# A change to a kernel

A Trainium2 kernel in Tile for eight cores. Each change is traced through the code before it is run; then its result is given, and at the end why.

## The inputs

From the reference program:

~~~python
kernel_name = 'mk_adj_preln_d4_adj_r2_604ab9'
~~~

The reference program's inputs, by name, type and shape, before any split over the cores:

~~~text
x: bfloat16 [4096, 128]
adj: bfloat16 [4096, 4096]
L0_gnn_W: bfloat16 [128, 128]
L0_gnn_b: bfloat16 [128]
L0_gnn_gamma: bfloat16 [128]
L0_gnn_beta: bfloat16 [128]
L1_gnn_W: bfloat16 [128, 128]
L1_gnn_b: bfloat16 [128]
L2_gnn_W: bfloat16 [128, 128]
L2_gnn_B: bfloat16 [128]
L2_gnn_mu: bfloat16 [1]
L2_gnn_sigma: bfloat16 [1]
L3_gnn_weight: bfloat16 [128, 128]
L3_gnn_bias: bfloat16 [128]
~~~

## The kernel

This version passes the check below.

~~~python
import math
from contextlib import ExitStack
import concourse.bass as bass
from concourse import mybir
BF = mybir.dt.bfloat16
F32 = mybir.dt.float32
ACT = mybir.ActivationFunctionType
ALU = mybir.AluOpType
AX = mybir.AxisListType
def input_shard_spec():
    a = ("core_a", "core_b", "hbm")
    return {"x": (a, None), "adj": (a, None)}
def kernel(tc, ins, outs):
    nc = tc.nc
    adj, out = ins["adj"], outs[0]
    G = [list(range(8))]
    with ExitStack() as es:
        pool = es.enter_context(tc.sbuf_pool(name="sb", bufs=1))
        st = es.enter_context(tc.sbuf_pool(name="st", bufs=3))
        ps = es.enter_context(tc.psum_pool(name="ps", bufs=2))
        def T(shape, dt, name, tag=None):
            return pool.tile(shape, dt, name=name, tag=tag or name)
        xn = T([128, 4, 128], BF, "xn")
        nc.sync.dma_start(out=xn[:], in_=ins["x"][:, :].rearrange("(p t) f -> p t f", t=4))
        W = [T([128, 128], BF, n) for n in ["L0_gnn_W", "L1_gnn_W", "L2_gnn_W", "L3_gnn_weight"]]
        nc.scalar.dma_start(out=W[0][:], in_=ins["L0_gnn_W"][:, :])
        b0 = T([128, 128], BF, "b0")
        nc.scalar.dma_start(out=b0[:], in_=bass.AP(ins["L0_gnn_b"], 0, [[0, 128], [1, 128]]))
        nc.scalar.preload_act_table_set("natural_log_exp_and_others")
        raw = [[T([128, 1024], BF, f"raw{t}{c}") for c in range(4)] for t in range(4)]
        adjv = adj[:, :].rearrange("(p t) c -> t p c", t=4)
        for t in range(4):
            for c in range(4):
                nc.sync.dma_start(out=raw[t][c][:], in_=adjv[t][:, c * 1024:(c + 1) * 1024])
        B2 = T([128, 128], BF, "B2")
        musg = T([128, 2], BF, "musg")
        cols = T([128, 3], BF, "cols")
        b3 = T([1, 128], BF, "b3")
        nc.sync.dma_start(out=musg[:, 0:1], in_=bass.AP(ins["L2_gnn_mu"], 0, [[0, 128], [1, 1]]))
        nc.sync.dma_start(out=musg[:, 1:2], in_=bass.AP(ins["L2_gnn_sigma"], 0, [[0, 128], [1, 1]]))
        for k, n in enumerate(["L0_gnn_gamma", "L0_gnn_beta", "L1_gnn_b"]):
            nc.sync.dma_start(out=cols[:, k:k + 1], in_=bass.AP(ins[n], 0, [[1, 128], [1, 1]]))
        for k, n in enumerate(["L1_gnn_W", "L2_gnn_W", "L3_gnn_weight"]):
            nc.sync.dma_start(out=W[k + 1][:], in_=ins[n][:, :])
        nc.sync.dma_start(out=B2[:], in_=bass.AP(ins["L2_gnn_B"], 0, [[0, 128], [1, 128]]))
        nc.sync.dma_start(out=b3[:], in_=bass.AP(ins["L3_gnn_bias"], 0, [[128, 1], [1, 128]]))
        pid = nc.vector.partition_id()
        wz = T([128, 512], BF, "wz")
        nc.vector.memset(wz[:], 0.0)
        ident = T([128, 128], BF, "ident")
        nc.gpsimd.memset(ident[:], 1.0)
        nc.gpsimd.affine_select(out=ident[:], in_=ident[:], pattern=[[-1, 128]], compare_op=ALU.is_equal,
                                fill=0.0, base=0, channel_multiplier=1)
        odiv = T([128, 1], BF, "odiv")
        nc.gpsimd.memset(odiv[:], 1.0 / 128)
        mhalf = T([128, 4], F32, "mhalf")
        nc.gpsimd.memset(mhalf[:], -0.5)
        tiny = T([128, 1], F32, "tiny")
        nc.gpsimd.memset(tiny[:], 1e-12)
        ones = T([128, 128], BF, "ones")
        nc.gpsimd.memset(ones[:], 1.0)
        cen = T([128, 128], BF, "cen")
        nc.vector.tensor_scalar(cen[:], ident[:], -1.0 / 128, None, ALU.add)
        nid = T([128, 128], BF, "nid")
        nc.vector.tensor_scalar(nid[:], ident[:], -1.0, 1.0, ALU.mult, ALU.add)
        bid = T([128, 128], BF, "bid")
        nc.vector.tensor_scalar(bid[:], ident[:], 1e30, None, ALU.mult)
        at = [T([128, 32, 128], BF, f"at{b}") for b in range(4)]
        S = [T([128, 32, 128], BF, f"S{b}") for b in range(4)]
        bnst = T([128, 4, 6], F32, "bnst")
        bnall = T([128, 8, 24], F32, "bnall")
        ev0 = [e[:, h] for e in [T([128, 2, 8, 128], BF, f"ev0{h}", tag=f"evo{h}") for h in range(2)] for h in range(2)]
        def bcst(cc, s, dst, src):
            inc = cc.remote_dma_broadcast_einops(dst, src, remote_sem=s, repeat="R p f -> S p R f")
            cc.wait_inc(s, inc, acquire=[dst])
        def blk(b):
            return slice(b * 128, (b + 1) * 128)
        class Plan:
            now, act, aq, late = 0.0, 0.0, [], []
        P = Plan()
        P.aq, P.late = [], []
        def later(t, fn):
            P.late.append((t, len(P.late), fn))
        def flush(t):
            while True:
                due = [e for e in P.late if e[0] <= t]
                if due:
                    e = min(due)
                    P.late[P.late.index(e)] = (1e9, e[1], None)
                    e[2]()
                    continue
                if P.aq and max(P.act, P.aq[0][0]()) <= t:
                    ready, cost, fn = P.aq.pop(0)
                    P.act = max(P.act, ready()) + cost
                    fn(P.act)
                    continue
                break
        def until(ok):
            t = P.now
            while not ok():
                t += 0.1
                flush(t)
        def step(dt):
            P.now += dt
            flush(P.now)
        xT = T([128, 512], BF, "xT")
        res = [xT]
        def ln_blk(b, Wl, emit, tag="m", onact=False, cent=None):
            lnp = ps.tile([128, 512], F32, name="lnp", tag=tag, bufs=1 if tag[0] == "a" else 2)
            xs = st.tile([128, 128], BF, name="xs")
            sq = st.tile([128, 128], BF, name="sq")
            hh = st.tile([128, 128], BF, name="hh")
            rst = st.tile([128, 1], F32, name="rst")
            rr = list(res)
            cc_ = lnp[:, 0:128]
            def p0():
                if cent is not None:
                    del rr[:2]
                for k, r in enumerate(rr):
                    nc.tensor.matmul(lnp[:, 0:128], lhsT=cen[:], rhs=r[:, blk(b)], start=k == 0, stop=k == len(rr) - 1)
            def p1():
                if onact:
                    nc.scalar.activation(sq[:], cc_, ACT.Square)
                    nc.scalar.activation(hh[:], cc_, ACT.Relu)
                    return
                if cent is None:
                    nc.vector.tensor_copy(xs[:], cc_)
                else:
                    nc.vector.tensor_tensor(xs[:], cc_, cent[:, blk(b)], ALU.add)
                nc.vector.tensor_tensor(sq[:], xs[:], xs[:], ALU.mult)
                nc.vector.tensor_scalar(hh[:], xs[:], 0.0, None, ALU.max)
            def p2():
                nc.tensor.matmul(lnp[:, 256:257], lhsT=sq[:], rhs=odiv[:], start=True, stop=True)
                nc.tensor.matmul(lnp[:, 128:256], lhsT=hh[:], rhs=Wl[:], start=True, stop=True)
            def p3():
                nc.vector.tensor_scalar(rst[:], lnp[:, 256:257], 1e-5, None, ALU.add)
                nc.gpsimd.tensor_tensor(rst[:], rst[:], mhalf[:, 0:1], ALU.pow)
            def p4():
                emit(lnp[:, 128:256], rst)
            return p0, p1, p2, p3, p4
        es.enter_context(tc.manual_schedule(engines={mybir.EngineType.PE, mybir.EngineType.DVE,
                                                     mybir.EngineType.Activation, mybir.EngineType.Pool}))
        colf = T([128, 3], F32, "colf")
        hb1 = T([128, 1], F32, "hb1")
        msf = T([128, 2], F32, "msf")
        gc = T([128, 4], F32, "gc")
        gd = T([128, 3], F32, "gd")
        def consts():
            g = nc.gpsimd
            nc.vector.reciprocal(msf[:], musg[:])
            g.tensor_copy(colf[:], cols[:])
            g.tensor_scalar(hb1[:], colf[:, 2:3], 0.5, None, ALU.mult)
            g.tensor_scalar(gd[:, 0:1], msf[:, 1:2], 0.5 ** 0.5, None, ALU.mult)
            g.tensor_scalar(gc[:, 1:2], msf[:, 0:1], 2.0, None, ALU.mult)
            g.tensor_scalar(gc[:, 2:3], gd[:, 0:1], -1.0, gd[:, 0:1], ALU.mult, ALU.mult)
            g.tensor_scalar(gc[:, 3:4], gc[:, 2:3], msf[:, 0:1], msf[:, 0:1], ALU.mult, ALU.mult)
            g.tensor_scalar(gd[:, 2:3], gc[:, 3:4], math.log(2 / math.pi ** 0.5), None, ALU.add)
            g.tensor_scalar(gd[:, 1:2], gd[:, 0:1], -1.0, msf[:, 0:1], ALU.mult, ALU.mult)
        PB = [0, 2, 3, 1]
        u = [T([128, 4096], F32, f"u{b}") for b in range(4)]
        flat = [[m[b][:].rearrange("p a b -> p (a b)") for b in range(4)] for m in (at, S)]
        def bmask(b, h):
            sl = slice(h * 2048, h * 2048 + 2048)
            nc.vector.tensor_scalar(flat[1][b][:, sl], flat[0][b][:, sl], 0.5, 1e30, ALU.is_ge, ALU.mult)
            if h == 0:
                return
            d = flat[1][b][:, bass.ds(pid * 512 + b * 128, 128)]
            nc.vector.tensor_tensor(d, d, bid[:], ALU.add)
        def mhalf_(b, h):
            sl = slice(h * 2048, h * 2048 + 2048)
            nc.vector.tensor_scalar(flat[1][b][:, sl], flat[0][b][:, sl], 0.5, None, ALU.is_lt)
        def mask(b, done=False):
            if not done:
                nc.vector.tensor_scalar(flat[1][b][:], flat[0][b][:], 0.5, None, ALU.is_lt)
            d = flat[1][b][:, bass.ds(pid * 512 + b * 128, 128)]
            nc.vector.tensor_tensor(d, d, nid[:], ALU.mult)
        def pre(h, n=1, eng=nc.gpsimd):
            sl = slice(h * 256, (h + n) * 256)
            s_ = flat[1][PB[3]][:, sl]
            eng.tensor_tensor(s_, s_, flat[0][PB[3]][:, sl], ALU.mult)
        def lnop(k, n=2):
            nc.scalar.activation(chunk(u, k, n), chunk(flat[1 if k >= 12 else 0], k, n), ACT.Ln, bias=tiny[:])
        CH = 1024
        nmul = [0] * 16
        def chunk(m, k, n=1):
            b, c = PB[k // 4], k % 4
            return m[b][:, c * CH:(c + n) * CH]
        def ebuf(k, n=1):
            b, c = PB[k // 4], k % 4
            v = u[b][:].bitcast(BF).rearrange("p (c h x) -> p c h x", c=4, h=2)
            return v[:, c:c + n, 0, :]
        seen = set()
        def uop(k, n=2):
            seen.update(("u", k + i) for i in range(n))
            x = chunk(u, k, n)
            nc.scalar.activation(x, x, ACT.Exp, scale=-1.0)
        def qop(k):
            assert ("u", k) in seen
            seen.add(("q", k))
            x = chunk(u, k)
            nc.vector.scalar_tensor_tensor(x, x, gc[:, 1:2], x, ALU.subtract, ALU.mult)
        def eop(k, n=2, gauss=False):
            assert all(("u" if gauss else "q", k + i) in seen for i in range(n)), k
            seen.update(("e", k + i) for i in range(n))
            x = chunk(u, k, n).rearrange("p (c x) -> p c x", c=n)
            y = ebuf(k, n)
            if k < 4 or k >= 12:
                y = chunk(flat[1], k, n).rearrange("p (c x) -> p c x", c=n)
                for i in range(n):
                    nmul[k + i] = 2
            if gauss:
                nc.scalar.activation(y, x, ACT.Derivative_Erf, scale=gd[:, 0:1], bias=gd[:, 1:2])
            else:
                nc.scalar.activation(y, x, ACT.Exp, scale=gc[:, 2:3], bias=gd[:, 2:3])
        def mul(k):
            assert ("e", k) in seen, k
            s_ = chunk(flat[1], k)
            nc.vector.tensor_tensor(s_, s_, ebuf(k)[:, 0, :], ALU.mult)
            nmul[k] = 2
        def badd(k, h):
            assert ("q", k) in seen, k
            sl = slice(h * 512, h * 512 + 512)
            x = chunk(u, k)[:, sl]
            nc.gpsimd.tensor_tensor(x, x, chunk(flat[1], k)[:, sl], ALU.add)
        def pmul(k, h, eng=nc.gpsimd):
            assert ("e", k) in seen, k
            s_ = chunk(flat[1], k)[:, h * 512:(h + 1) * 512]
            eng.tensor_tensor(s_, s_, ebuf(k)[:, 0, h * 512:(h + 1) * 512], ALU.mult)
            nmul[k] += 1
        dn = T([128, 4], F32, "dn")
        d3 = T([128, 4], F32, "d3")
        d3m = T([128, 4], F32, "d3m")
        s0n = T([128, 4, 128], F32, "s0n")
        mine0 = [T([128, 128], BF, f"mine0{b}") for b in range(4)]
        dbc = T([128, 512], F32, "dbc")
        y0 = T([128, 512], F32, "y0")
        with tc.collective(replica_groups=G, shared_outs=ev0 + [bnall[:]], sems=5) as cc:
            def warm(n, tag="acc3"):
                wp = ps.tile([128, 512], F32, name="wp", tag=tag, bufs=1 if tag[0] == "a" else 2)
                for _ in range(n):
                    nc.tensor.matmul(wp[:], lhsT=wz[:, 0:128], rhs=wz[:], start=True, stop=True)
            warm(6)
            xps = ps.tile([128, 512], BF, name="xps", tag="m")
            for t in range(4):
                nc.tensor.transpose(xps[:, blk(t)], xn[:, t, :], ident[:])
            nc.vector.tensor_copy(xT[:], xps[:])
            warm(2)
            lx = ps.tile([128, 512], F32, name="lnp", tag="m")
            nc.tensor.matmul(lx[:], lhsT=cen[:], rhs=xT[:], start=True, stop=True)
            sq0 = T([128, 512], BF, "sq0", tag="r1")
            hh0 = T([128, 512], BF, "hh0", tag="r2")
            rst0 = T([128, 4], F32, "rst0")
            nc.scalar.activation(sq0[:], lx[:], ACT.Square)
            nc.scalar.activation(hh0[:], lx[:], ACT.Relu)
            def tchunk(b, c):
                n = b * 4 + c
                tp = ps.tile([128, 8, 128], BF, name="tp", tag="m" if n >= 5 and n % 3 == 2 else "tp")
                for k in range(8):
                    rr, q = k // 4, k % 4
                    nc.tensor.transpose(tp[:, k, :], raw[b][c][:, rr * 512 + q:(rr + 1) * 512:4], ident[:])
                nc.vector.tensor_copy(at[b][:, c * 8:(c + 1) * 8, :], tp[:])
            def rchunk(b, c):
                for k in range(c * 8, c * 8 + 8):
                    nc.tensor.matmul(rsps[:, b:b + 1], lhsT=at[b][:, k, :], rhs=ones[:, 0:1], start=k == 0, stop=k == 31)
            def rsum(b):
                nc.vector.tensor_scalar(dn[:, b:b + 1], rsps[:, b:b + 1], 1e-6, None, ALU.add)
                nc.gpsimd.tensor_tensor(dn[:, b:b + 1], dn[:, b:b + 1], mhalf[:, 0:1], ALU.pow)
            def rsend(b):
                nc.vector.tensor_scalar(mine0[b][:], s0n[:, b, :], dn[:, b:b + 1], None, ALU.mult)
                bcst(cc, cc.sems[b], ev0[b], mine0[b][:])
            def rdiag(b):
                nc.gpsimd.tensor_scalar(dg[:, blk(b)], ident[:], dn[:, b:b + 1], None, ALU.mult)
                nc.gpsimd.tensor_copy(dhi[:, blk(b)], dg[:, blk(b)])
                nc.gpsimd.tensor_tensor(dlo[:, blk(b)], dg[:, blk(b)], dhi[:, blk(b)], ALU.subtract)
            def rdbc(b):
                nc.tensor.matmul(dps[:, blk(b)], lhsT=ones[:], rhs=dhi[:, blk(b)], start=True, stop=False)
                nc.tensor.matmul(dps[:, blk(b)], lhsT=ones[:], rhs=dlo[:, blk(b)], start=False, stop=True)
            def rd3():
                nc.vector.tensor_scalar(d3[:], rsps[:, 0:4], 1.0, 1e-30, ALU.add, ALU.max)
                nc.vector.tensor_scalar(d3m[:], rsps[:, 0:4], 1.0, 0.0, ALU.add, ALU.is_gt)
            acc = {}
            def unit0(q, b):
                if q == 0:
                    acc[b] = ps.tile([128, 128], F32, name=f"acc{b}", bufs=1)
                for r in range(8):
                    nc.tensor.matmul(acc[b][:], lhsT=ev0[q][:, r, :], rhs=at[b][:, r * 4 + q, :],
                                     start=q == 0 and r == 0, stop=q == 3 and r == 7)
            tchunk(0, 0)
            lnop(0, 1)
            warm(1)
            pv0 = ps.tile([128, 512], F32, name="lnp", tag="m")
            for b in range(4):
                nc.tensor.matmul(pv0[:, b:b + 1], lhsT=sq0[:, blk(b)], rhs=odiv[:], start=True, stop=True)
            nc.vector.tensor_scalar(rst0[:], pv0[:, 0:4], 1e-5, None, ALU.add)
            nc.gpsimd.tensor_tensor(rst0[:], rst0[:], mhalf[:], ALU.pow)
            pw0 = ps.tile([128, 512], F32, name="lnp", tag="m")
            for b in range(4):
                nc.tensor.matmul(pw0[:, blk(b)], lhsT=hh0[:, blk(b)], rhs=W[0][:], start=True, stop=True)
            rsps = ps.tile([128, 512], F32, name="lnp", tag="m")
            dps = ps.tile([128, 512], F32, name="dps", tag="acc3", bufs=1)
            dg = T([128, 512], F32, "dg", tag="rn")
            dhi = T([128, 512], BF, "dhi")
            dlo = T([128, 512], BF, "dlo")
            sops = {12: [lambda: lnop(4)], 13: [lambda: lnop(6), lambda: uop(4), lambda: uop(6)],
                    17: [lambda: lnop(8), lambda: lnop(10), lambda: uop(8), lambda: uop(10)]}
            units = {15: [(0, 0)], 17: [(0, 1), (0, 2), (1, 0), (1, 1)]}
            for k in range(1, 18):
                b, c = divmod(k, 4)
                if k < 16:
                    tchunk(b, c)
                if k == 1:
                    for j in range(4):
                        nc.scalar.activation(s0n[:, j, :], pw0[:, blk(j)], ACT.Copy, scale=rst0[:, j:j + 1])
                        nc.gpsimd.tensor_tensor(s0n[:, j, :], s0n[:, j, :], b0[:], ALU.add)
                    lnop(1, 1)
                if k == 3:
                    lnop(2)
                    uop(0)
                    uop(2)
                b2, c2 = divmod(k - 2, 4)
                if k >= 2:
                    rchunk(b2, c2)
                    if c2 == 3:
                        rsum(b2)
                    if c2 == 0 and b2 > 0:
                        rsend(b2 - 1)
                    if c2 == 1 and 0 < b2 < 3:
                        rdiag(b2 - 1)
                    if c2 == 3 and 0 < b2 < 3:
                        rdbc(b2 - 1)
                for e in units.get(k, []):
                    unit0(*e)
                for fn in sops.get(k, []):
                    fn()
            bmask(PB[0], 0)
            rsend(3)
            mask(PB[3])
            rdiag(2)
            rdiag(3)
            bmask(PB[0], 1)
            consts()
            for h in range(5):
                pre(h)
            for e in [(1, 2), (2, 0), (2, 1)]:
                unit0(*e)
            rdbc(2)
            unit0(2, 2)
            nc.vector.tensor_copy(dbc[:, 0:384], dps[:, 0:384])
            rd3()
            pre(8, 8, nc.vector)
            dps = ps.tile([128, 512], F32, name="lnp", tag="m")
            rdbc(3)
            nc.vector.tensor_copy(dbc[:, 384:512], dps[:, 384:512])
            mask(2)
            for q in range(3):
                unit0(q, 3)
            for b in range(4):
                unit0(3, b)
            for b in range(4):
                nc.vector.tensor_tensor(y0[:, blk(b)], acc[b][:], dbc[:, blk(b)], ALU.mult)
                if b > 0:
                    nc.vector.bn_stats(bnst[:, b - 1, :], y0[:, blk(b - 1)])
            nc.vector.bn_stats(bnst[:, 3, :], y0[:, blk(3)])
            bcst(cc, cc.sems[4], bnall[:], bnst[:].rearrange("p a b -> p (a b)"))
            pre(5)
            pre(6)
            mhalf_(3, 0)
        ACTS = [(-0.8, "u", 12, 1), (5.35, "u", 13, 1), (6.4, "u", 14, 1), (6.45, "u", 15, 1), (8.6, "e", 0, 2), (8.65, "e", 2, 2),
                (13.9, "e", 4, 1), (15.0, "e", 5, 1), (15.1, "e", 6, 1), (17.1, "g", 7, 1),
                (18.61, "g", 8, 2), (18.615, "g", 10, 2), (18.63, "g", 12, 2), (18.64, "g", 14, 2)]
        for t, o, k, n in ACTS:
            later(t, {"u": lambda k=k, n=n: uop(k, n), "e": lambda k=k, n=n: eop(k, n),
                      "g": lambda k=k, n=n: eop(k, n, True)}[o])
        later(17.05, lambda: nc.scalar.preload_act_table_set("erf_derivative"))
        for k, t in enumerate([-0.1, 0.0, 1.2, 2.4, 6.5, 9.8, 11.0]):
            later(t, lambda k=k: qop(k))
        for k in range(4):
            for h in range(2):
                later([0.1, 0.2, 1.3, 2.5][k], lambda k=k, h=h: badd(k, h))
        for k, t in zip((4, 5, 7, 8, 9, 10), [15.6, 18.26, 19.5, 20.0, 20.05, 21.7]):
            later(t, lambda k=k: mul(k))
        for h in range(2):
            later([18.27, 19.52][h], lambda h=h: pmul(6, h, (nc.gpsimd, nc.vector)[h]))
        later(21.75, lambda: pmul(11, 0))
        later(21.8, lambda: pmul(11, 1, nc.vector))
        later(4.0, lambda: nc.gpsimd.tensor_tensor(d3[:], d3[:], mhalf[:], ALU.pow))
        later(9.5, lambda: mhalf_(3, 1))
        later(10.2, lambda: mask(3, True))
        later(10.3, lambda: nc.vector.tensor_tensor(d3[:], d3[:], d3m[:], ALU.mult))
        ev = [[T([128, 8, 128], BF, f"ev{l}{q}", tag=f"raw{l}{q}") for q in range(4)] for l in range(4)]
        ev4 = [T([128, 8, 2, 128], BF, f"ev4{h}", tag=f"evo{h}") for h in range(2)]
        mine = [[T([128, 128], BF, f"mine{l}{b}") for b in range(4)] for l in range(5)]
        with tc.collective(replica_groups=G, shared_outs=[e[:] for l in ev for e in l] + [e[:] for e in ev4], sems=20) as cc:
            sent = set()
            def send(l, b):
                sent.add((l, b))
                bcst(cc, cc.sems[l * 4 + b], ev[l][b][:], mine[l][b][:])
            ORDER = [(0, 0), (0, 1), (1, 0), (1, 1), (2, 0), (2, 1), (0, 2), (1, 2),
                     (3, 0), (3, 1), (2, 2), (3, 2), (0, 3), (1, 3), (2, 3), (3, 3)]
            UNIT = 0.53
            def agg(l, M, done):
                acc = [ps.tile([128, 128], F32, name=f"acc{b}", bufs=1) for b in range(4)]
                for q, b in ORDER:
                    until(lambda: (l, q) in sent )
                    for r in range(8):
                        nc.tensor.matmul(acc[b][:], lhsT=ev[l][q][:, r, :], rhs=M[b][:, r * 4 + q, :],
                                         start=q == 0 and r == 0, stop=q == 3 and r == 7)
                    step(UNIT)
                    if q == 3:
                        done(b, acc[b])
            r0 = T([128, 512], BF, "r0")
            r1 = T([128, 512], BF, "r1")
            c4 = ps.tile([128, 512], F32, name="c4", tag="m")
            c4s = T([128, 512], F32, "c4s")
            pr = ps.tile([128, 512], F32, name="pr", tag="m")
            rn = T([128, 4, 128], F32, "rn")
            nc.tensor.matmul(c4[:], lhsT=cen[:], rhs=xT[:], start=True, stop=False)
            nc.tensor.matmul(pr[:], lhsT=ones[0:1, :], rhs=b3[:].rearrange("o (a f) -> o a f", a=1).to_broadcast([1, 4, 128]), start=True, stop=False)
            def e_res(r, bs):
                for b in bs:
                    nc.tensor.matmul(pr[:, blk(b)], lhsT=r[:, blk(b)], rhs=ident[:], start=False, stop=r is r1 and b == 3)
            e_res(xT, range(4))
            warm(9)
            later(17.0, lambda: (e_res(r1, range(3)), warm(2, "acc1")))
            later(18.5, lambda: e_res(r1, [3]))
            later(21.85, lambda: nc.vector.tensor_copy(rn[:].rearrange("p a b -> p (a b)"), pr[:]))
            mv = T([128, 2], F32, "mv")
            nc.vector.bn_aggr(mv[:], bnall[:].rearrange("p a b -> p (a b)"))
            ab = T([128, 2], F32, "ab")
            nc.vector.tensor_scalar(ab[:, 0:1], mv[:, 1:2], 1e-5, None, ALU.add)
            nc.gpsimd.tensor_tensor(ab[:, 0:1], ab[:, 0:1], mhalf[:, 0:1], ALU.pow)
            pre(7)
            nc.vector.tensor_tensor(ab[:, 0:1], ab[:, 0:1], colf[:, 0:1], ALU.mult)
            nm = T([128, 1], F32, "nm")
            nc.vector.tensor_scalar(nm[:], mv[:, 0:1], -1.0, None, ALU.mult)
            nc.vector.scalar_tensor_tensor(ab[:, 1:2], nm[:], ab[:, 0:1], colf[:, 1:2], ALU.mult, ALU.add)
            res.append(r0)
            def scaled(l, b):
                def emit(pw, rst):
                    nc.vector.tensor_scalar(mine[l][b][:], pw, rst[:], None, ALU.mult)
                    send(l, b)
                return emit
            def relu_bn(b):
                if b % 2 == 0:
                    nc.scalar.activation(r0[:, blk(b)], y0[:, blk(b)], ACT.Relu, bias=ab[:, 1:2], scale=ab[:, 0:1])
                    return
                t0 = st.tile([128, 128], F32, name="t0")
                nc.vector.tensor_scalar(t0[:], y0[:, blk(b)], ab[:, 0:1], ab[:, 1:2], ALU.mult, ALU.add)
                nc.vector.tensor_scalar(r0[:, blk(b)], t0[:], 0.0, None, ALU.max)
            parts = [ln_blk(b, W[1], scaled(0, b), f"acc{b}" if b < 2 else "tp", True) for b in range(4)]
            relu_bn(0)
            relu_bn(1)
            parts[0][0]()
            parts[1][0]()
            parts[0][1]()
            relu_bn(2)
            relu_bn(3)
            warm(1)
            parts[0][2]()
            parts[0][3]()
            parts[1][1]()
            parts[2][0]()
            parts[1][2]()
            parts[1][3]()
            parts[3][0]()
            warm(1)
            parts[2][1]()
            parts[0][4]()
            parts[2][2]()
            parts[2][3]()
            warm(1)
            parts[3][1]()
            parts[1][4]()
            parts[3][2]()
            parts[3][3]()
            parts[2][4]()
            parts[3][4]()
            nc.tensor.matmul(c4[:], lhsT=cen[:], rhs=r0[:], start=False, stop=True)
            e_res(r0, range(4))
            warm(1)
            lnop(12)
            lnop(14)
            later(10.0, lambda: nc.vector.tensor_copy(c4s[:], c4[:]))
            nc.scalar.preload_act_table_set("exp_and_others")
            P.now = 0.0
            flush(P.now)
            def at_time(t):
                P.now = max(P.now, t)
                flush(P.now)
            def silu(dst, a):
                th = st.tile([128, 128], F32, name="th")
                nc.scalar.activation(th[:], a[:], ACT.Tanh, bias=hb1[:], scale=0.5)
                zb = st.tile([128, 128], F32, name="zb")
                nc.vector.tensor_scalar(zb[:], a[:], colf[:, 2:3], 0.5, ALU.add, ALU.mult)
                nc.vector.scalar_tensor_tensor(dst, th[:], 1.0, zb[:], ALU.add, ALU.mult)
            x1 = T([128, 512], BF, "x1")
            def l1a(b, a):
                silu(x1[:, blk(b)], a)
                def rest():
                    pw = ps.tile([128, 128], F32, name="pw", tag="tp")
                    nc.tensor.matmul(pw[:], lhsT=x1[:, blk(b)], rhs=W[1][:], start=True, stop=True)
                    nc.vector.tensor_copy(mine[1][b][:], pw[:])
                    send(1, b)
                later(P.now + (1.0 if b == 1 else 1.2), rest)
            agg(0, at, l1a)
            res.append(r1)
            def chain(b, Wl, emit, t, tag="m", d=(0.0, 0.2, 0.7, 0.8, 1.6), onact=False, cent=None):
                for p, dt in zip(ln_blk(b, Wl, emit, tag, onact, cent), d):
                    later(t + dt, p)
            def l1b(b, a):
                silu(r1[:, blk(b)], a)
                def emit(pw, rst):
                    nc.vector.scalar_tensor_tensor(mine[2][b][:], pw, rst[:], B2[:], ALU.mult, ALU.add)
                    send(2, b)
                t, d = [(0.75, (0.0, 0.02, 1.0, 1.05, 1.95)), (0.62, (0.0, 0.02, 1.1, 1.15, 1.7)),
                        (1.16, (0.0, 0.02, 0.9, 0.91, 1.1)), (0.3, (0.0, 0.02, 0.94, 0.95, 2.14))][b]
                chain(b, W[2], emit, P.now + t, "m" if b == 1 else "tp", d)
            agg(1, at, l1b)
            r2 = T([128, 512], BF, "r2")
            res.append(r2)
            def l2(b, a):
                nc.vector.tensor_scalar(r2[:, blk(b)], a[:], math.pi ** 0.5 / 2, None, ALU.mult)
                def emit(pw, rst):
                    nc.vector.tensor_scalar(mine[3][b][:], pw, rst[:], d3[:, b:b + 1], ALU.mult, ALU.mult)
                    send(3, b)
                chain(b, W[3], emit, P.now + 0.5, "tp", cent=c4s, d=(0.0, 0.2, 1.05, 1.1, 2.0))
            acc = [ps.tile([128, 128], F32, name=f"acc{b}", bufs=1) for b in range(4)]
            rdone = set()
            def resid(b):
                rdone.add(b)
                pr2 = ps.tile([128, 128], F32, name="pr2", tag="m")
                nc.tensor.matmul(pr2[:], lhsT=r2[:, blk(b)], rhs=ident[:], start=True, stop=True)
                nc.vector.tensor_tensor(rn[:, b, :], pr2[:], rn[:, b, :], ALU.add)
            outv = out[:, :].rearrange("(r p h b) f -> h p r (b f)", r=8, h=2, b=2, p=128)
            po = {}
            def l2unit(js, b, first, last):
                until(lambda: all((2, q) in sent for q in {j % 4 for j in js}) and all(nmul[4 * PB.index(b) + c] == 2 for c in {j // 8 for j in js}))
                for n, j in enumerate(js):
                    nc.tensor.matmul(acc[b][:], lhsT=ev[2][j % 4][:, j // 4, :], rhs=S[b][:, j, :],
                                     start=first and n == 0, stop=last and n == 7)
                step(UNIT)
                if last:
                    l2(b, acc[b])
                    later(P.now + 2.5, lambda: resid(b))
            def l3unit(q, b):
                until(lambda: (3, q) in sent)
                if q == PB[0]:
                    po[b] = ps.tile([128, 128], F32, name=f"po{b}", tag=f"acc{b}", bufs=1)
                if q == PB[3]:
                    nc.tensor.matmul(po[b][:], lhsT=ident[:], rhs=mine[3][b][:], start=False, stop=False)
                for r in range(8):
                    nc.tensor.matmul(po[b][:], lhsT=at[b][:, r * 4 + q, :], rhs=ev[3][q][:, r, :],
                                     start=q == PB[0] and r == 0, stop=q == PB[3] and r == 7)
                step(UNIT)
                if q == PB[3]:
                    until(lambda: b in rdone)
                    nc.vector.scalar_tensor_tensor(mine[4][b][:], po[b][:], d3[:, b:b + 1], rn[:, b, :], ALU.mult, ALU.add)
                    bcst(cc, cc.sems[16 + b], ev4[b // 2][:, :, b % 2, :], mine[4][b][:])
                    if b % 2:
                        nc.sync.dma_start(out=outv[b // 2], in_=ev4[b // 2][:].rearrange("p r b f -> p r (b f)"))
            def qj(q):
                return [r * 4 + q for r in range(8)]
            at_time(17.9)
            l2unit(qj(0), PB[0], True, False)
            at_time(18.25)
            l2unit(qj(1), PB[0], False, False)
            at_time(18.95)
            warm(3, "m")
            l2unit(qj(2), PB[0], False, False)
            warm(1, "m")
            at_time(20.1)
            l2unit(qj(0), PB[1], True, False)
            l2unit(qj(3), PB[0], False, True)
            for q in range(1, 4):
                l2unit(qj(q), PB[1], False, q == 3)
            for h in range(4):
                l2unit(range(h * 8, h * 8 + 8), PB[2], h == 0, h == 3)
            for h in range(2):
                l2unit(range(h * 8, h * 8 + 8), PB[3], h == 0, h == 3)
            for h in range(2, 4):
                l2unit(range(h * 8, h * 8 + 8), PB[3], h == 0, h == 3)
            for q in PB:
                for b in PB if q != PB[3] else range(4):
                    l3unit(q, b)
            flush(1e7)
~~~

## The check

Each version is built for the chip and then run in the instruction-level simulator with its race detector on. The run must end, and the outputs must be finite and agree with the reference within bounds. A version can fail by a data race, a semaphore race, a deadlock, NaN or inf, wrong values, a read of memory that it has not written, or a refusal by the build. The simulator fills memory that was never written with NaN and refuses most reads of bytes that still belong to an earlier tile. Tile gives a tile its slot at its first write; tiles of one tag take their slots in the order in which the code first writes them, while other ready work may be reordered; a deadlock over slots is found when the kernel is built.

## Change 1, to the kernel above

~~~diff
--- before.py
+++ after.py
@@ -377,9 +377,10 @@
         for k in range(4):
             for h in range(2):
                 later([0.1, 0.2, 1.3, 2.5][k], lambda k=k, h=h: badd(k, h))
-        for k, t in zip((4, 5, 7, 8, 9, 10), [15.6, 18.26, 19.5, 20.0, 20.05, 21.7]):
+        for k, t in zip((5, 7, 8, 9, 10), [18.26, 19.5, 20.0, 20.05, 21.72]):
             later(t, lambda k=k: mul(k))
         for h in range(2):
+            later([16.5, 17.2][h], lambda h=h: pmul(4, h))
             later([18.27, 19.52][h], lambda h=h: pmul(6, h, (nc.gpsimd, nc.vector)[h]))
         later(21.75, lambda: pmul(11, 0))
         later(21.8, lambda: pmul(11, 1, nc.vector))
@@ -423,7 +424,7 @@
             warm(9)
             later(17.0, lambda: (e_res(r1, range(3)), warm(2, "acc1")))
             later(18.5, lambda: e_res(r1, [3]))
-            later(21.85, lambda: nc.vector.tensor_copy(rn[:].rearrange("p a b -> p (a b)"), pr[:]))
+            later(23.9, lambda: nc.vector.tensor_copy(rn[:].rearrange("p a b -> p (a b)"), pr[:]))
             mv = T([128, 2], F32, "mv")
             nc.vector.bn_aggr(mv[:], bnall[:].rearrange("p a b -> p (a b)"))
             ab = T([128, 2], F32, "ab")
@@ -512,8 +513,8 @@
                 def emit(pw, rst):
                     nc.vector.scalar_tensor_tensor(mine[2][b][:], pw, rst[:], B2[:], ALU.mult, ALU.add)
                     send(2, b)
-                t, d = [(0.75, (0.0, 0.02, 1.0, 1.05, 1.95)), (0.62, (0.0, 0.02, 1.1, 1.15, 1.7)),
-                        (1.16, (0.0, 0.02, 0.9, 0.91, 1.1)), (0.3, (0.0, 0.02, 0.94, 0.95, 2.14))][b]
+                t, d = [(0.75, (0.0, 0.02, 1.0, 1.05, 2.1)), (0.62, (0.0, 0.02, 1.1, 1.15, 1.9)),
+                        (1.13, (0.0, 0.02, 0.93, 0.94, 1.13)), (0.3, (0.0, 0.02, 0.94, 0.95, 2.14))][b]
                 chain(b, W[2], emit, P.now + t, "m" if b == 1 else "tp", d)
             agg(1, at, l1b)
             r2 = T([128, 512], BF, "r2")
@@ -523,7 +524,7 @@
                 def emit(pw, rst):
                     nc.vector.tensor_scalar(mine[3][b][:], pw, rst[:], d3[:, b:b + 1], ALU.mult, ALU.mult)
                     send(3, b)
-                chain(b, W[3], emit, P.now + 0.5, "tp", cent=c4s, d=(0.0, 0.2, 1.05, 1.1, 2.0))
+                chain(b, W[3], emit, P.now + 0.3, "tp", cent=c4s, d=(0.0, 0.02, 1.05, 1.1, 1.9))
             acc = [ps.tile([128, 128], F32, name=f"acc{b}", bufs=1) for b in range(4)]
             rdone = set()
             def resid(b):
@@ -541,7 +542,7 @@
                 step(UNIT)
                 if last:
                     l2(b, acc[b])
-                    later(P.now + 2.5, lambda: resid(b))
+                    later(P.now + 3.2, lambda: resid(b))
             def l3unit(q, b):
                 until(lambda: (3, q) in sent)
                 if q == PB[0]:
@@ -569,8 +570,8 @@
             l2unit(qj(2), PB[0], False, False)
             warm(1, "m")
             at_time(20.1)
+            l2unit(qj(3), PB[0], False, True)
             l2unit(qj(0), PB[1], True, False)
-            l2unit(qj(3), PB[0], False, True)
             for q in range(1, 4):
                 l2unit(qj(q), PB[1], False, q == 3)
             for h in range(4):
~~~

### Trace

1. The diff, hunk by hunk.
   - Hunk 1: `mul(4)` on Vector at 15.6 becomes `pmul(4, 0)` at 16.5 and `pmul(4, 1)` at 17.2 on GpSimd. `mul(10)` moves from 21.7 to 21.72. For chunk 4 the buffers are `S[2]` and `u[2]`, with counter `nmul[4]`.
   - Hunk 2: the copy `pr` to `rn` moves from 21.85 to 23.9. `pr` is a PSUM tile of tag "m", and `rn` is SBUF of tag "rn".
   - Hunk 3: `l1b` offsets change for b = 0, 1, 2 (tags "tp" and "m", rotating `rst`).
   - Hunk 4: the `l2` chain starts 0.3 after the unit instead of 0.5, with new offsets.
   - Hunk 5: `resid(b)` moves from 2.5 to 3.2 after the last unit of b.
   - Hunk 6: `l2unit(qj(3), PB[0], False, True)` goes ahead of `l2unit(qj(0), PB[1], True, False)`.

2. Hunk 1: is chunk 4 ready, and are its operands legal on GpSimd? `eop(4)` is queued at 13.9 and adds ("e", 4) to `seen`, so the assertion in `pmul` holds at 16.5. For k = 4, `b, c = PB[1], 0`, so b is 2. The operands are `flat[1][2][:, 0:512]` and then `[:, 512:1024]`, with matching halves of `ebuf(4)`. All are bf16 in SBUF, which GpSimd may access. `mask(2)` wrote S[2] earlier. Each call adds 1 to `nmul[4]`, reaching 2 at 17.2. The consumer `l2unit(qj(0), PB[1], ...)` needs `nmul[4..7] == 2` and comes after 20.1. Tile orders the accesses through the tiles. This place closes.

3. The clock, needed for the rest. `P.now` is 0.0 before `agg(0)`. Each unit calls `step(0.53)`, and `until` uses a local `t` that does not move `P.now`. All four (0, q) sends are emitted before that.
   - `agg(0)` ends at 16 x 0.53 = 8.48. Its done calls come at units 9, 10, 12 and 16, which is 4.77, 5.30, 6.36 and 8.48.
   - The `rest` calls follow at 5.97, 6.30, 7.56 and 9.68.
   - `agg(1)` first needs q = 3 at 8.48 + 8 x 0.53 = 12.72, after 9.68, so no `until` runs ahead.
   - Its done calls come at 13.25, 13.78, 14.84 and 16.96.

4. Hunk 3: do slots or sends get stuck?
   - b=0: 14.00 to 16.10. b=1: 14.40 to 16.30. b=2: 15.97 to 17.10. b=3: 17.26 to 19.40.
   - Tag "tp" has 2 slots. b=0 and b=2 overlap, and b=3 starts after b=0 has emitted its last reader, so a slot is returned by work already in the queues.
   - `rst` has 3 slots. The writes come at 15.05, 15.55, 16.91 and 18.21, and the fourth needs the b=0 slot, whose reader was emitted at 16.10.
   
   This closes. The sends (2, 0) to (2, 3) exist at 16.10, 16.30, 17.10 and 19.40.

5. Hunk 6 and the layer 2 clock. `at_time(17.9)` sets 17.9. Unit (0, b=0) ends at 18.43 and unit 1 at 18.96, and `at_time(18.95)` changes nothing. Unit 2 ends at 19.49. `at_time(20.1)` sets 20.1 and flushes everything due, including the (2, 3) send at 19.40. Next is now `l2unit(qj(3), PB[0], False, True)`. Its `until` holds at once: (2, 3) is sent, and `nmul[0..3]` was set by the `eop` calls at 8.6 and 8.65. The matmuls into `acc[0]` run with `stop` at n = 7. `step` gives 20.63. Accumulation in acc[0] still starts with qj(0) and ends with qj(3), so the sum itself is unaffected.

6. Hunk 4: `l2(0)` starts its chain at 20.93: p0 20.93, p1 20.95, p2 21.98, p3 22.03, p4 22.83. p0 uses `r1` and `r2` after `del rr[:2]`, and `r2[:, blk(0)]` is written by the Vector line in `l2`. `c4s` was copied at 10.0. This chain closes.

7. Hunks 2 and 5 together: does the copy into `rn` still come before `resid(0)`? `resid` contains `nc.vector.tensor_tensor(rn[:, b, :], pr2[:], rn[:, b, :], ALU.add)`, which reads `rn`. The only other writer of `rn` is `later(23.9, lambda: nc.vector.tensor_copy(rn[:]..., pr[:]))`. For b = 0, `later(P.now + 3.2, ...)` gives 20.63 + 3.2 = 23.83, which is less than 23.9. Before the change the last unit of b = 0 came second after 20.1, so `P.now` was 21.16 and `resid(0)` came at 23.66, after 21.85.

8. Could some flush still run the copy first? `flush` takes `min(due)`, ordered by time and then index, so 23.83 precedes 23.9 whenever both are due. The copy could lead only if a flush reached 23.9 before `resid(0)` was registered, and the largest flush time by then is 20.63.
   
   The units after it:
   - b = 2 ends at 21.16, 21.69, 22.22 and 22.75. `nmul` for 5, 6 and 7 reaches 2 by 18.26, 19.52 and 19.5.
   - b = 3 ends at 23.28, 23.81, 24.34 and 24.87. Chunk 10 is done at 21.72.
   - The flush at 23.81 runs neither, while the next one, towards 24.34, emits `resid(0)` first and the copy second.
   
   The manual schedule covers Vector, so emission order is Vector order here. Even a dependency tracker would order the copy after the read, as a write after a read.

9. What does `resid(0)` read? `rn = T([128, 4, 128], F32, "rn")` has tag "rn", which `dg` also uses (`tag="rn"`, bufs=1, written by `rdiag`). No write to `rn` has been made under that name, so the first access reads bytes that are unwritten for this tile and belonged to `dg`. The copy at 23.9 would then also wipe the added `r2` block, a wrong value that comes later.

10. Remaining place: `pr2` needs an "m" slot while `pr` still holds one. `c4` was released after 10.0, and the `lnp` of b=1 and the `warm` tiles use the other slot and finish, so `pr2` has a slot. The later `resid` calls (b = 2 at 25.95) follow 23.9 and are sound.

11. Weighing: the read in `resid(0)` precedes the only fill of `rn` on every schedule, by 0.07 in the planned clock. It is met before the lost residual can show in an output. The forecast is a read of memory not written for `rn`, still carrying the bytes of `dg`. A refusal by the build, or wrong values, is a less likely form of the same fault.

Verdict before the run: it reads memory that it has not written, or goes out of bounds (chance of passing: 3 in 100).

### Result

The version read memory that it had not written, or went out of bounds.

~~~text
concourse.bass_interp.WorkerFailure: Worker process crashed during simulation: 1 (exit code 1), 2 (exit code 1), 3 (exit code 1), 4 (exit code 1), 5 (exit code 1), 6 (exit code 1), 7 (exit code 1), 8 (exit code 1)
Worker 1 raised RuntimeError: Attempt to read data for sbuf tensor rn_825 (id: 120) accessed memory that's potentially conflicting with
- dg_267 (line 22, id: 76)
(The other workers' errors are in this exception's `raised`, and on stderr.)
~~~

## Trying a fix

Steps 7 to 9 found this fault: `rn_825` is the tile that `resid(0)` reads at 23.83, before the copy at 23.9 has written it, and `dg_267` is the earlier tile of tag "rn". The copy must precede 23.83; 23.7 keeps both delays.

~~~diff
--- before.py
+++ after.py
@@ -425,5 +425,5 @@
             later(17.0, lambda: (e_res(r1, range(3)), warm(2, "acc1")))
             later(18.5, lambda: e_res(r1, [3]))
-            later(23.9, lambda: nc.vector.tensor_copy(rn[:].rearrange("p a b -> p (a b)"), pr[:]))
+            later(23.7, lambda: nc.vector.tensor_copy(rn[:].rearrange("p a b -> p (a b)"), pr[:]))
             mv = T([128, 2], F32, "mv")
             nc.vector.bn_aggr(mv[:], bnall[:].rearrange("p a b -> p (a b)"))
~~~

The flush at 23.81 now emits the copy, and `resid(0)` follows in the flush towards 24.34, so `rn` is filled before its first read. All writes to `pr` are emitted by 18.5. The copy frees an "m" slot before `pr2` asks for one, and the "tp" chains still fit two slots. The remaining residual calls, at 25.95 and later, follow. The remaining risk is a second fault hidden by the crash, such as in the moved chains. Chance of passing: 93 in 100.

The patched version passed the check.

The run confirms the order: with the copy at 23.7, `rn` is filled before `resid(0)`, and no second fault shows in the simulator; the patched version was not run on a chip. It cures the fault and gives up 0.2 of the copy's delay, keeping every other hunk. A `resid` offset of 3.3 would put block 0 at 23.93, after the copy at 23.9, but was not tried. No hunk was tested alone.

## Why change 1 failed

The bytes of a tile that a read covers must be written before that read, and most reads of bytes that still belong to an earlier tile are refused; the rule comes from the check. In the kernel before the change, 21.85 against 21.16 + 2.5 = 23.66 kept the order. By the code, a chip would be harmed too: the late copy overwrites block 0, so the `r2` residual is lost from that output.

The trace in hindsight. The forecast was right. Step 7 decided it, and step 8 showed that no earlier flush reaches the copy. Recounted, one remark is false: in step 5 the (2, 3) send at 19.40 does not wait for `at_time(20.1)`, because the `step(UNIT)` that ends unit 2 already flushes to 19.49. Nothing in the forecast turns on it. The first run settles that the build accepted the order and that the read is refused before any output is compared. The second fault in step 9, the wiped `r2` block, has the same cause and is gone from the patched version. That version keeps the other edits, so the closures in steps 2, 4, 5 and 6 fit its pass in the simulator. The pass does not test step 10, where `pr` still holds its slot, because there the copy out of `pr` comes before `pr2`; what supports step 10 is that the failing version was built, since a deadlock over slots is found at the build.

To carry over. When a hand-timed queue moves the only fill of a tile, or reorders units that set a reader's time as `P.now` plus an offset, recompute the earliest reader's time and compare it with the fill, above all where the tile shares a tag with an earlier one.
